# A change to a kernel

A Trainium2 kernel in raw Bass. Each change is traced through the code before it is run; then its result is given, and at the end why.

## The inputs

The reference program's inputs, by name, type and shape:

~~~text
x: float32 [32, 128, 128]
cond_1024: float32 [32, 128]
L0_cond_weight: float32 [128, 128]
L0_attn_W_qkv: float32 [128, 3072]
L0_attn_W_out: float32 [1024, 128]
L0_cond2_W_f: float32 [128, 128]
L0_cond2_b_f: float32 [128]
L0_cond2_W_i: float32 [128, 128]
L0_cond2_b_i: float32 [128]
L0_cond2_W_h: float32 [128, 128]
L0_cond2_b_h: float32 [128]
L0_ffn_cn_w1: float32 [128, 128]
L0_ffn_cn_b1: float32 [128]
L0_ffn_cn_w2: float32 [128, 64]
L0_ffn_cn_b2: float32 [64]
L0_ffn_cn_w3: float32 [64, 32]
L0_ffn_cn_b3: float32 [32]
L0_ffn_cn_w4: float32 [32, 1]
L0_ffn_cn_b4: float32 [1]
L0_ffn_gc_w1: float32 [128, 64]
L0_ffn_gc_b1: float32 [64]
L0_ffn_gc_w2: float32 [64, 32]
L0_ffn_gc_b2: float32 [32]
L0_ffn_gc_w3: float32 [32, 1]
L0_ffn_gc_b3: float32 [1]
L0_ffn_adaptive_range: float32 [1]
L1_cond_gate_w: float32 [384, 4]
L1_cond_gate_b: float32 [4]
L1_cond_time_w: float32 [128, 8]
L1_cond_time_b: float32 [8]
L1_cond_ew1: float32 [4, 128, 512]
L1_cond_eb1: float32 [4, 512]
L1_cond_ew2: float32 [4, 512, 128]
L1_cond_eb2: float32 [4, 128]
L1_cond_sw1: float32 [128, 512]
L1_cond_sb1: float32 [512]
L1_cond_sw2: float32 [512, 128]
L1_cond_sb2: float32 [128]
L1_attn_Wq: float32 [128, 128]
L1_attn_bq: float32 [128]
L1_attn_Wk: float32 [128, 128]
L1_attn_bk: float32 [128]
L1_attn_Wv: float32 [128, 128]
L1_attn_bv: float32 [128]
L1_attn_gamma: float32 [128]
L1_attn_beta: float32 [128]
L1_cond2_base_layer: float32 [128, 128]
L1_cond2_w1: float32 [128, 128]
L1_cond2_b1: float32 [128]
L1_cond2_w2: float32 [128, 2048]
L1_cond2_b2: float32 [2048]
L1_cond2_ln_g: float32 [128]
L1_cond2_ln_b: float32 [128]
L1_ffn_slot_init: float32 [64, 128]
L1_ffn_w1: float32 [256, 64]
L1_ffn_b1: float32 [64]
L1_ffn_w2: float32 [64, 64]
L1_ffn_b2: float32 [64]
L1_ffn_tau: float32 [1]
L1_ffn_Wih: float32 [384, 128]
L1_ffn_Whh: float32 [384, 128]
L1_ffn_bih: float32 [384]
L1_ffn_bhh: float32 [384]
L1_ffn_wq: float32 [128, 32]
L1_ffn_bq: float32 [32]
L1_ffn_wk: float32 [128, 32]
L1_ffn_bk: float32 [32]
L1_ffn_wv: float32 [128, 128]
L1_ffn_bv: float32 [128]
L1_ffn_ln_g: float32 [128]
L1_ffn_ln_b: float32 [128]
L1_ffn_wvp: float32 [128, 128]
L1_ffn_bvp: float32 [128]
L1_ffn_wo: float32 [128, 128]
L1_ffn_bo: float32 [128]
~~~

## The kernel

This version passes the check below. Parts that the changes do not touch are left out, as marked.

~~~python
from contextlib import ExitStack
import numpy as np
import concourse.bass as bass
from concourse import mybir
F32 = mybir.dt.float32
F32R = mybir.dt.float32r
BF16 = mybir.dt.bfloat16
ALU = mybir.AluOpType
ACTF = mybir.ActivationFunctionType
AX = mybir.AxisListType
B, T, D = 32, 128, 128
N = B * T
NEG = -1e30
COLS = [
    ("wqT", 1024), ("wkT", 1024), ("w0", 128), ("wv", 1024), ("wout", 1024),
    ("condT", 32), ("ident", 128), ("mask", 128),
    ("wfT", 128), ("wiT", 128), ("whT", 128), ("bf", 1), ("bi", 1), ("bh", 1),
    ("cw1", 128), ("cw2", 64), ("cw3", 64), ("cw4", 256), ("cb1", 1), ("cb2", 1), ("cb3", 1), ("cb4", 1),
    ("gw1", 64), ("gw2", 32), ("gw3", 128), ("gb1", 1), ("gb2", 1), ("gb3", 1), ("ar", 1), ("twist", 128),
    ("gatew", 12), ("gateb", 4), ("timew", 8), ("timeb", 8), ("lower", 16),
    ("ew1", 2048), ("eb1", 16), ("ew2", 2048), ("eb2", 4), ("sw1", 512), ("sb1", 4), ("sw2", 512), ("sb2", 1),
    ("aq", 128), ("bq", 1), ("ak", 128), ("bk", 1), ("av", 128), ("bv", 128), ("gamma", 1), ("beta", 1),
# ... lines 23 to 31 stand in the diff
    OFF[_n] = (_at, _c)
    _at += _c
WIDE = _at
FIRST = OFF["condT"][0]
class Queue:
    def __init__(self, eng, new_sem, name):
        self.eng, self.new_sem, self.name = eng, new_sem, name
        self.seen = {}
        self.stage("s0")
    def stage(self, label):
        self.sem = self.new_sem(f"{self.name}_{label}")
        self.n = 0
    def wait(self, toks):
        need = {}
        todo = list(toks)
        while todo:
            t = todo.pop()
            if t is None:
                continue
            if isinstance(t, list):
                todo += t
                continue
            s, v = t
            if v > need.get(id(s), (s, 0))[1]:
                need[id(s)] = (s, v)
        for k, (s, v) in need.items():
            if self.seen.get(k, 0) < v:
                self.eng.wait_ge(s, v)
                self.seen[k] = v
    def do(self, make, *toks, inc=True):
        self.wait(toks)
        ins = make(self.eng)
        if not inc:
            return None
        self.n += 1
        ins.then_inc(self.sem, 1)
        return (self.sem, self.n)
    def last(self):
        return (self.sem, self.n) if self.n else None
def build(nc, xT_d, w_d, out_d):
    ctx = ExitStack()
    with ctx:
# ... lines 74 to 77 left out
        PB = [ctx.enter_context(nc.psum_tensor(f"PB{i}", [128, 512], F32)) for i in range(8)]
        W = sb("W", [128, WIDE - FIRST])
        XF = sb("XF", [128, N])
        HF = sb("HF", [128, N])
        XT = sb("XT", [128, N])
# ... lines 83 to 86 left out
        def w(name, rows=128, a=0, b=None):
            o, c = OFF[name]
            b = c if b is None else b
            if o < FIRST:
                return W1[0:rows, o + a:o + b]
            return W[0:rows, o - FIRST + a:o - FIRST + b]
        used = [0]
        def sm(cols):
            a = used[0]
            used[0] += cols
            assert used[0] <= 1600
            return small[:, a:a + cols]
# ... lines 99 to 103 left out
        def ar(cols):
            a = area["a"]
            area["a"] += cols
            assert area["a"] <= area["cols"], area
            return area["AR"][:, a:a + cols]
# ... lines 109 to 117 left out
        engines = [pe, act, dve, pool]
        s_w = [new_sem(f"s_w{i}") for i in range(4)]
        s_x = [new_sem(f"s_x{i}") for i in range(4)]
        s_out = new_sem("s_out")
# ... lines 122 to 134 left out
        def barrier(label, cols, rcols=0):
            toks = [e.last() for e in engines]
            for e in engines:
                e.stage(label)
                e.wait(toks)
            scope.close()
            scratch(label, cols, rcols)
        CH = 8
        def cs(tile, c, n=512):
            return tile[:, c * n:(c + 1) * n]
        def v4(ap):
            return ap.rearrange("p (b t) -> p b t", b=4)
        ident = w("ident")
# ... lines 148 to 150 left out
        c_eps8, c_eps5, c_zero = sm(1), sm(1), sm(1)
# ... lines 152 to 154 left out
        ones = sm(128)
        t_ones = pool.do(lambda e: e.memset(ones, 1.0))
        AH, AL_ = rr(2048), rr(2048)
        VH, VL = rr(1024), rr(1024)
        t_A = []
        for s in range(2):
            for hf in range(2):
                k = 2 * s + hf
                for f in range(4):
                    fo = 4 * hf + f
# ... lines 165 to 167 left out
                al = AL_.rearrange("p (f s j) -> p f s j", f=8, s=2)[:, 4 * hf:4 * hf + 4, s, :]
                b3 = PB[k][:, :].rearrange("p (f j) -> p f j", f=4)
# ... lines 170 to 174 left out
        t2 = dve.do(lambda e: e.tensor_tensor(ys2, ysT, ysT, ALU.mult), t_ys)
# ... lines 176 to 181 left out
        UH, UL = [rr(256) for _ in range(2)], [rr(256) for _ in range(2)]
        KH = [rr(1024).rearrange("p (h b j) -> p h b j", h=4, b=2) for _ in range(3)]
        KL = [rr(1024).rearrange("p (h b j) -> p h b j", h=4, b=2) for _ in range(3)]
        VX = [ar(2080).rearrange("p (b v) -> p b v", b=2) for _ in range(2)]
        SS = [W1[:, i * 512:(i + 1) * 512] for i in range(4)]
        PT = [ar(512) for _ in range(2)]
# ... lines 188 to 191 left out
        FG, IG, SM = GS[:, 0:512], GS[:, 512:1024], GS[:, 1024:1536]
        ov = [pool.do(lambda e, i=i: e.memset(VX[i].rearrange("p b v -> p (b v)"), 1.0)) for i in range(2)]
# ... lines 194 to 199 left out
        tok_u, tok_k, tok_v = {}, {}, {}
        last_s, last_pv, u_readers = {}, {}, {}
        xs_r, uf_r = [None], [None]
        tok_x = {}
        def pair3(bank_ap, lh, ll, rh, rl, toks, inc=True):
# ... lines 205 to 247 left out
        k_max, k_exp, k_T, k_cp, k_pv, k_on, k_ot, k_otc, k_y = ({} for _ in range(9))
# ... lines 249 to 311 left out
        def gated(c):
# ... lines 313 to 337 left out
            tf = pool.do(lambda e: e.tensor_tensor(IG, IG, SM, ALU.mult), tr)
            ti = pool.do(lambda e: e.tensor_tensor(FG, FG, SM, ALU.mult), tr)
# ... lines 340 to 406 left out
        barrier("s3", 8192, 18432)
# ... lines 408 to 413 left out
        th = dve.do(lambda e: e.tensor_scalar(b4h, w("gb3"), 0.5, None, ALU.mult))
        th2 = dve.do(lambda e: e.tensor_scalar(b4h2, w("cb4"), 0.5, None, ALU.mult))
        t7 = dve.do(lambda e: e.tensor_scalar(ar07, w("ar"), 0.7, None, ALU.mult))
        t3_ = dve.do(lambda e: e.tensor_scalar(ar03, w("ar"), 0.3, None, ALU.mult))
        H1 = [ar(1024) for _ in range(4)]
# ... lines 419 to 421 left out
        fr = [pj_free.get(k) for k in range(8)]
        bk = [0]
        def nb():
            k = bk[0] % 8
            bk[0] += 1
            return k
# ... lines 428 to 453 left out
        def couple(p):
            S, Tw = cs(HF, p, 1024), cs(XT, p, 1024)
            upS, upT, r1 = [None, None], [None, None], None
            for y in range(3):
# ... lines 458 to 503 left out
                if y == 1:
                    tx = [pool.do(lambda e: e.tensor_tensor(cs(XF, 2 * p + s), cs(XF, 2 * p + s), cs(S, s), ALU.add), upS[s]) for s in range(2)]
# ... lines 506 to 516 left out
        for _ in range(3):
# ... lines 518 to 522 left out
        sc, tmod, lg, wbc, dg = sm(4), sm(8), sm(4), sm(128), sm(128)
        R = 32
        t_w = [None]
        def gates():
            ta = dve.do(lambda e: e.tensor_tensor(agg[:, 32:64], hs, psm, ALU.add), t_agg)
# ... lines 528 to 533 left out
            for j in range(3):
                tg = pe.do(lambda e: e.matmul(PB[p][0:32, 0:4], agg[:, 32 * j:32 * j + 32], w("gatew", 128, 4 * j, 4 * j + 4),
# ... lines 536 to 558 left out
            ta = dve.do(lambda e: e.tensor_tensor(c1, sA, sB, ALU.is_gt), t)
            tb = dve.do(lambda e: e.tensor_tensor(c2, sA, sB, ALU.is_equal), t)
            tb = dve.do(lambda e: e.tensor_tensor(cmp2[0:R, :], cmp2[0:R, :], w("lower", R), ALU.mult), tb)
# ... lines 562 to 587 left out
        gn, dn = [0], [0]
# ... lines 589 to 607 left out
        def down(c, x, k, i, toks):
# ... lines 609 to 625 left out
            b3 = bank.rearrange("p (b t) -> p b t", b=4)
# ... lines 627 to 660 left out
        live = []
        moe = None
        while live or starts:
# ... lines 664 to 673 left out
            for gnr in list(live):
                if next(gnr, "over") == "over":
                    live.remove(gnr)
            for _ in range(3 if left[0] < 4 else 1):
                if splits and len(starts) < 2:
                    hi, lo, src, k = splits.pop()
                    t_ws.append(split(cs(hi, k), cs(lo, k), cs(src, k)))
        barrier("s5", 11600, 12288)
# ... lines 682 to 688 stand in the diff
        GG = [ar(512) for _ in range(2)]
        XA = ar(256).rearrange("p (b r) -> p b r", r=8)
        XBP = [ar(128) for _ in range(2)]
        HX = ar(2048)
        ae, aeT, hT = ar(128), ar(32), ar(32)
        QH, QL, KH, KL = rr(512), rr(512), rr(512), rr(512)
# ... lines 695 to 700 stand in the diff
        mv, mhalf = sm(64), sm(4)
        t_half = pool.do(lambda e: e.memset(mhalf, -0.5))
        m3 = mv.rearrange("p (q s) -> p q s", s=2)
        bns = [sm(6) for _ in range(2)]
        s_q = [new_sem(f"s_q{i}") for i in range(2)]
        s_k = [new_sem(f"s_k{i}") for i in range(2)]
        sp = Queue(nc.sync, new_sem, "sp")
# ... lines 708 to 710 left out
        tok_q, tok_k, tok_v, tok_m, tok_x2 = {}, {}, {}, {}, {}
        last_s, last_pv, last_ks, x2_r, v_r = {}, {}, {}, {}, {}
        r_parts = {"q": None, "k": None, "QT": None, "KT": None, "KMB": None}
        def spread(hi, lo, order, dst, s, toks, c):
            sp.wait([toks])
            for g in range(4):
                for rep in range(3):
                    src = (hi, lo)[order[rep]]
                    nc.sync.dma_start(dst[32 * rep:32 * rep + 32, g * 512:(g + 1) * 512].bitcast(F32), src[32 * g:32 * g + 32, :].bitcast(F32)).then_inc(s, 16)
            return (s, 16 * 12 * (c // 2 + 1))
        def proj5(c):
# ... lines 722 to 726 left out
            th = dve.do(lambda e: e.tensor_scalar(QH, QT, nisq8, None, ALU.mult), t, r_parts["q"])
# ... lines 728 to 738 left out
            th = dve.do(lambda e: e.tensor_copy(KH, KT), t, r_parts["k"])
# ... lines 740 to 747 left out
            pj_free[k] = tok_x2[c] = act.do(lambda e: e.activation(X2[i], bank[:, :], ACTF.Copy), tp, x2_r.get(c - 2))
            yield
            t = dve.do(lambda e: e.tensor_reduce(xsum[:, 4 * c:4 * c + 4], v4(X2[i]), AX.X, ALU.add), tok_x2[c])
            ta = dve.do(lambda e: e.tensor_scalar(qm[:, 4 * c:4 * c + 4], xsum[:, 4 * c:4 * c + 4], 0.0, None, ALU.not_equal), t)
            tok_m[c] = dve.do(lambda e: e.tensor_scalar(iqm[:, 4 * c:4 * c + 4], qm[:, 4 * c:4 * c + 4], -1.0, 1.0, ALU.mult, ALU.add), ta)
            yield
        def projv(q):
            c = q // 4
# ... lines 756 to 764 stand in the diff
        U = len(units)
        k_max, k_exp, k_T, k_cp, k_S, k_ks = ({} for _ in range(6))
        bank_free, bn_r, ln_w, ln_free = {}, {}, {}, {}
        def b_K(u):
            q, g = units[u]
            c, b = q // 4, q % 4
            last_ks[c] = k_ks[u] = pool.do(lambda e: e.tensor_tensor(
                KS[u % 4][0:96, :, :], KR[c % 2][0:96, g * 512 + b * 128:g * 512 + (b + 1) * 128].unsqueeze(1).broadcast_to([96, 4, 128]),
# ... lines 773 to 790 left out
        def b_T(u):
            bank, r = PB[4], u % 4
            for h in range(4):
                t = pe.do(lambda e: e.transpose(bank[:, h * 128:(h + 1) * 128], SS[r][:, h * 128:(h + 1) * 128], ident),
                          k_exp[u], k_cp.get(u - 1), inc=h == 3)
            k_T[u] = t
            k_cp[u] = act.do(lambda e: e.activation(PT[u % 2], bank[:, :], ACTF.Copy), t, k_pv.get(u - 2))
        def b_PV(u):
            q, g = units[u]
            c, b = q // 4, q % 4
# ... lines 801 to 808 stand in the diff
            c, b = q // 4, q % 4
            o3 = PB[2 + q % 2][:, 0:144].rearrange("p (h v) -> p h v", h=16)
            r = rc[q % 2]
            sl = cs(LN[c % 2], b, 128)
            t = dve.do(lambda e: e.tensor_scalar(r.unsqueeze(2), o3[:, :, 8:9], iqm[:, q:q + 1], None, ALU.add), last_pv[q], tok_m[c])
            t = dve.do(lambda e: e.reciprocal(r, r), t)
            t = dve.do(lambda e: e.tensor_scalar(r, r, qm[:, q:q + 1], None, ALU.mult), t)
            bank_free[q] = t = dve.do(lambda e: e.tensor_tensor(sl.rearrange("p (h v) -> p h v", h=16), o3[:, :, 0:8],
# ... lines 817 to 822 left out
        def adapt():
            st6, mv6, r6 = sm(6), sm(2), sm(1)
            tz = pool.do(lambda e: e.memset(HX, 0.0))
# ... lines 826 to 858 left out
        def finish(c):
            q0 = 4 * c
            bn = [bn_r[q0 + b] for b in range(4)]
            t_r = pool.do(lambda e: e.tensor_scalar(rstd[:, q0:q0 + 4].unsqueeze(2), m3[:, q0:q0 + 4, 1:2], 1e-8, None, ALU.add), bn)
            t_r = pool.do(lambda e: e.tensor_tensor(rstd[:, q0:q0 + 4], rstd[:, q0:q0 + 4], mhalf, ALU.pow), t_r, t_half)
            t_b = pool.do(lambda e: e.tensor_scalar(cs(XF, c), cs(XF, c), w("beta"), None, ALU.add))
            yield
            for b in range(4):
# ... lines 867 to 877 stand in the diff
                tp = pe.do(lambda e: e.transpose(bank[:, b * 128:(b + 1) * 128], XF[:, (q0 + b) * 128:(q0 + b + 1) * 128], ident), t, pj_free[k], inc=b == 3)
            pj_free[k] = tx3[c] = act.do(lambda e: e.activation(cs(XT, c), bank[:, :], ACTF.Copy), tp)
            yield
            hh, i = c // 4, c % 2
            bank, k = pj()
            tp = pe.do(lambda e: e.matmul(bank[:, :], XA[:, 16 * hh:16 * hh + 16, :].rearrange("p b r -> p (b r)"), cs(XF, c), start=True, stop=True),
                       t_xa, t, pj_free[k])
# ... lines 885 to 890 stand in the diff
            r_gg[c] = tp = pe.do(lambda e: e.matmul(bank[:, :], XBP[hh], GG[i], start=False, stop=True), tg, t_xb)
            pj_free[k] = tx4[c] = dve.do(lambda e: e.tensor_tensor(cs(HF, c), cs(XF, c), bank[:, :], ALU.add), tp, v_r[c])
            yield
        th_hx = adapt()
        for _ in proj5(0):
# ... lines 896 to 900 left out
        for s in range(U + 6):
# ... lines 902 to 920 left out
            if s >= 7 and (s - 4) % 4 == 3 and (s - 4) // 4 < 32:
                q = (s - 4) // 4
                b_N(q)
                if q % 4 == 3:
                    fill.append(finish(q // 4))
            while fill and next(fill[0], "over") == "over":
                fill.pop(0)
# ... lines 928 to 1116 stand in the diff
    wide = np.zeros((128, WIDE), f)
    def put(name, a):
        o, c = OFF[name]
        a = np.asarray(a)
        assert a.shape[1] == c, (name, a.shape)
        wide[0:a.shape[0], o:o + c] = a
    def col(name, a):
        put(name, np.asarray(a).reshape(-1, 1))
    def row(name, a, rows=128):
        a = np.asarray(a).reshape(1, -1)
        put(name, np.broadcast_to(a, (rows, a.shape[1])))
# ... lines 1128 to 1146 left out
    both = np.zeros((128, 64), f)
# ... lines 1148 to 1150 left out
    both = np.zeros((64, 256), f)
# ... lines 1152 to 1155 left out
    col("cb2", np.tile(np.asarray(inp["L0_ffn_cn_b2"]), 2))
    col("cb3", np.tile(np.asarray(inp["L0_ffn_cn_b3"]), 2))
# ... lines 1158 to 1202 left out
    put("lw2b", w2[1].reshape(128, 1024))
    b2 = np.asarray(inp["L1_cond2_b2"]).reshape(2, 128, 8)
    put("lb2a", b2[0])
    put("lb2b", np.tile(b2[1].T, (16, 1)))
    put("base", inp["L1_cond2_base_layer"])
    put("bm16", (np.arange(128)[:, None] // 8 == np.arange(16)[None, :]).astype(f))
    w1 = np.asarray(inp["L1_ffn_w1"])
# ... lines 1210 to 1217 stand in the diff
    put("bih", np.asarray(inp["L1_ffn_bih"]).reshape(3, 128).T)
    put("bhh", np.asarray(inp["L1_ffn_bhh"]).reshape(3, 128).T)
    put("slotT", np.asarray(inp["L1_ffn_slot_init"]).T)
    put("fwq", inp["L1_ffn_wq"])
    col("fbq", inp["L1_ffn_bq"])
    put("fwk", inp["L1_ffn_wk"])
# ... lines 1224 to 1236 stand in the diff
    import concourse.bacc as _bacc
    from concourse.bass_utils import run_bass_kernel_spmd as _run
    nc = _bacc.Bacc("TRN2", target_bir_lowering=False, num_devices=1)
    arrays = pack(inputs)
    aps = [nc.dram_tensor(n, a.shape, F32, kind="ExternalInput").ap() for n, a in arrays.items()]
    out = nc.dram_tensor("out_0", (B, T, D), F32, kind="ExternalOutput").ap()
# ... lines 1243 to 1245 left out
~~~

## The check

Each version is built for the chip and then run in the instruction-level simulator with its race detector on. The run must end, and the outputs must be finite and agree with the reference within bounds. A version can fail by a data race, a semaphore race, a deadlock, NaN or inf, wrong values, a read of memory that it has not written, or a refusal by the build. The simulator fills memory that was never written with NaN and refuses most reads of bytes that still belong to an earlier tile.

## Change 1, to the kernel above

~~~diff
--- before.py
+++ after.py
@@ -23,9 +23,9 @@
     ("hm", 4),
     ("cond", 128), ("lng", 128), ("lnb", 128), ("lw1", 128), ("lb1", 1), ("lw2a", 1024), ("lw2b", 1024),
     ("lb2a", 8), ("lb2b", 128), ("base", 128), ("bm16", 16),
-    ("fw1a", 64), ("fw1b", 64), ("fb1", 1), ("fw2", 64), ("fb2", 64), ("tau", 1), ("wihT", 384), ("whhT", 384),
+    ("fw1a", 64), ("fw1b", 64), ("fb1", 1), ("fw2", 64), ("tau", 1), ("wihT", 384), ("whhT", 384),
     ("bih", 3), ("bhh", 3), ("slotT", 64), ("fwq", 32), ("fbq", 1), ("fwk", 32), ("fbk", 1), ("fwv", 128),
-    ("fbv", 128), ("flng", 128), ("flnb", 128), ("wvp", 128), ("bvp", 1), ("wo", 128), ("bo", 128), ("pmask", 128),
+    ("fbv", 128), ("flng", 1), ("flnb", 1), ("wvpT", 128), ("bvp", 1), ("wo", 128), ("bo", 128), ("pmask", 128),
 ]
 OFF, _at = {}, 0
 for _n, _c in COLS:
@@ -682,7 +682,7 @@
         QT, KT, KMB = ar(512), ar(512), ar(512)
         X2 = [ar(512) for _ in range(2)]
         VT = [ar(128) for _ in range(2)]
-        VY = [ar(144) for _ in range(3)]
+        VY = [ar(272) for _ in range(3)]
         SS = [ar(512) for _ in range(4)]
         PT = [ar(512) for _ in range(2)]
         LN = [ar(512) for _ in range(2)]
@@ -695,6 +695,7 @@
         QS = [rr(2048) for _ in range(2)]
         KR = [rr(2048) for _ in range(2)]
         KS = [rr(512).rearrange("p (h j) -> p h j", h=4) for _ in range(4)]
+        ov = [pool.do(lambda e, i=i: e.memset(VY[i], 0.0)) for i in range(3)]
         mx = [sm(4) for _ in range(4)]
         rc = [sm(16) for _ in range(2)]
         xsum, qm, iqm, rstd = sm(32), sm(32), sm(32), sm(32)
@@ -756,9 +757,9 @@
             bank, k = pj()
             v_r[c] = tp = pe.do(lambda e: e.matmul(bank[:, 0:128], HF[:, q * 128:(q + 1) * 128], w("av"), start=True, stop=True), pj_free[k])
             pj_free[k] = t = dve.do(lambda e: e.tensor_tensor(VT[q % 2], bank[:, 0:128], w("bv"), ALU.add), tp, tok_v.get(q - 2))
-            vv = VY[q % 3].rearrange("p (h v) -> p h v", v=9)
+            vv = VY[q % 3][:, 0:144].rearrange("p (h v) -> p h v", v=9)
             ta = dve.do(lambda e: e.tensor_scalar(vv[:, :, 0:8], VT[q % 2].rearrange("p (h v) -> p h v", v=8), 0.0,
-                                                  qm[:, q:q + 1], ALU.max, ALU.mult), t, tok_m[c], last_pv.get(q - 3))
+                                                  qm[:, q:q + 1], ALU.max, ALU.mult), t, tok_m[c], ov[q % 3], last_pv.get(q - 3))
             tok_v[q] = [ta, dve.do(lambda e: e.tensor_copy(vv[:, :, 8:9], qm[:, q:q + 1].unsqueeze(1).broadcast_to([128, 16, 1])),
                                    tok_m[c], last_pv.get(q - 3))]
         units = [(q, g) for q in range(32) for g in range(4)]
@@ -801,8 +802,8 @@
             bank = PB[2 + q % 2]
             for h in range(4):
                 o = 9 * (4 * g + h)
-                t = pe.do(lambda e: e.matmul(bank[:, o:o + 9], PT[u % 2][:, h * 128:(h + 1) * 128], VY[q % 3][:, o:o + 9], start=True, stop=True),
-                          k_cp[u], tok_v[q], bank_free.get(q - 2), inc=h == 3)
+                t = pe.do(lambda e: e.matmul(bank[:, o:o + 128], PT[u % 2][:, h * 128:(h + 1) * 128], VY[q % 3][:, o:o + 128], start=True, stop=True),
+                          k_cp[u], tok_v[q], ov[q % 3], bank_free.get(q - 2), inc=h == 3)
             k_pv[u] = t
             last_pv[q] = t
         def b_N(q):
@@ -867,11 +868,13 @@
                 sl = cs(LN[c % 2], b, 128)
                 t = dve.do(lambda e: e.tensor_scalar(sl, sl, m3[:, q0 + b, 0:1], rstd[:, q0 + b:q0 + b + 1], ALU.subtract, ALU.mult), t_r, bn)
             yield
+            yield
             bank, k = pj()
             for b in range(4):
                 tp = pe.do(lambda e: e.transpose(bank[:, b * 128:(b + 1) * 128], cs(LN[c % 2], b, 128), ident), t, pj_free[k], inc=b == 3)
             ln_free[c] = tp
             pj_free[k] = t = dve.do(lambda e: e.scalar_tensor_tensor(cs(XF, c), bank[:, :], w("gamma"), cs(XF, c), ALU.mult, ALU.add), tp, t_b)
+            yield
             yield
             bank, k = pj()
             for b in range(4):
@@ -885,6 +888,7 @@
             pj_free[k] = tg = dve.do(lambda e: e.tensor_tensor(v4(GG[i]), v4(bank[:, :]),
                                                                w("bm16", 128, 4 * (c % 4), 4 * (c % 4) + 4).unsqueeze(2).broadcast_to([128, 4, 128]), ALU.mult),
                                      tp, r_gg.get(c - 2))
+            yield
             yield
             bank, k = pj()
             pe.do(lambda e: e.matmul(bank[:, :], w("base"), cs(XF, c), start=True, stop=False), pj_free[k], inc=False)
@@ -928,189 +932,234 @@
         for f in fill:
             for _ in f:
                 pass
-        barrier("s7", 19200)
-        smean, b1e, tinv, b2s = sm(1), sm(1), sm(1), sm(64)
+        barrier("s7", 25600)
+        fr = [None] * 8
+        bk = [0]
+        H1all = ar(4096)
+        H1 = [cs(H1all, c) for c in range(8)]
+        AL = ar(2048)
+        ATT = ar(2048)
+        XTM = ar(32 * 129).rearrange("p (q d) -> p q d", d=129)
+        LG = [ar(256) for _ in range(2)]
+        MR = [ar(256) for _ in range(2)]
+        hn, wvo, bvo = ar(64), ar(128), ar(128)
+        tiles = [[ar(512) for _ in range(5)] for _ in range(4)]
+        smean, b1e, tinv, br, bz, nq = sm(1), sm(1), sm(1), sm(1), sm(1), sm(1)
+        m8 = [sm(32) for _ in range(2)]
+        sums = [sm(4) for _ in range(2)]
+        t_h1 = pool.do(lambda e: e.memset(H1all[64:65, :], 1.0))
+        t_one = pool.do(lambda e: e.memset(XTM[:, :, 128:129], 1.0), t_h1)
+        t_bo = [pool.do(lambda e, c=c: e.tensor_tensor(v4(cs(XT, c)), v4(cs(XT, c)), w("bo").unsqueeze(1).broadcast_to([128, 4, 128]), ALU.add))
+                for c in range(CH)]
         t = dve.do(lambda e: e.tensor_reduce(smean, w("slotT"), AX.X, ALU.add))
         t = dve.do(lambda e: e.tensor_scalar(smean, smean, 1.0 / 64, None, ALU.mult), t)
-        t = pe.do(lambda e: e.matmul(PB[7][0:64, 0:1], w("fw1b"), smean, start=True, stop=True), t)
-        t_b1 = dve.do(lambda e: e.tensor_tensor(b1e[0:64, :], PB[7][0:64, 0:1], w("fb1", 64), ALU.add), t)
-        ta = dve.do(lambda e: e.tensor_scalar(tinv, w("tau"), -1.0, None, ALU.mult))
-        ta = dve.do(lambda e: e.tensor_tensor(tinv, tinv, w("tau"), ALU.max), ta)
-        ta = dve.do(lambda e: e.tensor_scalar(tinv, tinv, 0.1, None, ALU.add), ta)
-        t_ti = dve.do(lambda e: e.reciprocal(tinv, tinv), ta)
-        AL = ar(2048)
-        XTM = ar(4096)
-        H1 = [ar(512) for _ in range(2)]
-        LG = [ar(256) for _ in range(2)]
-        MR = [ar(256) for _ in range(2)]
-        m8 = [sm(32) for _ in range(2)]
-        sums = [sm(4) for _ in range(2)]
-        r_h, r_lg, fr7, txm, tal = [None, None], [None, None], [t_b1] * 8, {}, {}
+        k = nb()
+        t = pe.do(lambda e: e.matmul(PB[k][0:64, 0:1], w("fw1b"), smean, start=True, stop=True), t)
+        fr[k] = t_b1 = dve.do(lambda e: e.tensor_tensor(b1e[0:64, :], PB[k][0:64, 0:1], w("fb1", 64), ALU.add), t)
+        th1 = []
         for c in range(CH):
+            k = nb()
+            tp = pe.do(lambda e: e.matmul(PB[k][0:64, :], w("fw1a"), cs(HF, c), start=True, stop=True), fr[k])
+            fr[k] = t = act.do(lambda e: e.activation(H1[c][0:64, :], PB[k][0:64, :], ACTF.Gelu, bias=b1e[0:64, :]), tp, t_b1)
+            th1.append(t)
+        t = dve.do(lambda e: e.tensor_scalar(tinv, w("tau"), -1.0, None, ALU.mult))
+        t = dve.do(lambda e: e.tensor_tensor(tinv, tinv, w("tau"), ALU.max), t)
+        t = dve.do(lambda e: e.tensor_scalar(tinv, tinv, 0.1, None, ALU.add), t)
+        t_ti = dve.do(lambda e: e.reciprocal(tinv, tinv), t)
+        bih, bhh = w("bih"), w("bhh")
+        t_bs = []
+        for dst, g in ((br, 0), (bz, 1)):
+            t = dve.do(lambda e: e.tensor_tensor(dst, bih[:, g:g + 1], bhh[:, g:g + 1], ALU.add))
+            t_bs.append(dve.do(lambda e: e.tensor_scalar(dst, dst, 0.5, None, ALU.mult), t))
+        sc7 = float(32.0 ** -0.5)
+        t_nq = dve.do(lambda e: e.tensor_scalar(nq, w("fbq"), -sc7, None, ALU.mult))
+        k = nb()
+        tp = pe.do(lambda e: e.matmul(PB[k][:, 0:64], w("whhT", 128, 256, 384), w("slotT"), start=True, stop=True), fr[k])
+        fr[k] = t_hn = dve.do(lambda e: e.tensor_scalar(hn, PB[k][:, 0:64], bhh[:, 2:3], 0.5, ALU.add, ALU.mult), tp)
+        k = nb()
+        tp = pe.do(lambda e: e.matmul(PB[k][:, 0:128], w("wvpT"), w("wo"), start=True, stop=True), fr[k], inc=False)
+        tp = pe.do(lambda e: e.matmul(PB[k][:, 128:256], w("bvp").broadcast_to([128, 128]), w("wo"), start=True, stop=True))
+        t_vo = act.do(lambda e: e.activation(wvo, PB[k][:, 0:128], ACTF.Copy), tp)
+        fr[k] = t_bvo = dve.do(lambda e: e.tensor_copy(bvo, PB[k][:, 128:256]), tp, t_vo)
+        txm, tal, tatt = {}, {}, {}
+        r_lg, r_mr, r_m8 = [None, None], [None, None], [None, None]
+        def b4(ap):
+            return ap.rearrange("p (b s) -> p b s", b=4)
+        def route(c):
             i = c % 2
-            k = 4 * i
-            tp = pe.do(lambda e: e.matmul(PB[k][0:64, :], w("fw1a"), cs(HF, c), start=True, stop=True), fr7[k])
-            fr7[k] = th = act.do(lambda e: e.activation(H1[i][0:64, :], PB[k][0:64, :], ACTF.Gelu, bias=b1e[0:64, :]), tp, t_b1, r_h[i])
+            k = nb()
             for b in range(4):
-                r_h[i] = tp = pe.do(lambda e: e.matmul(PB[k + 1][:, b * 64:(b + 1) * 64], H1[i][0:64, b * 128:(b + 1) * 128], w("fw2", 64), start=True, stop=True),
-                                    th, fr7[k + 1], inc=b == 3)
-            l3 = LG[i].rearrange("p (b s) -> p b s", b=4)
-            fr7[k + 1] = t = dve.do(lambda e: e.tensor_tensor(l3, PB[k + 1][:, 0:256].rearrange("p (b s) -> p b s", b=4),
-                                                     w("fb2").unsqueeze(1).broadcast_to([128, 4, 64]), ALU.add), tp, r_lg[i])
-            t = dve.do(lambda e: e.tensor_scalar(LG[i], LG[i], tinv, None, ALU.mult), t, t_ti)
-            tq = []
+                tl = pe.do(lambda e: e.matmul(PB[k][:, b * 64:(b + 1) * 64], H1[c][0:65, b * 128:(b + 1) * 128], w("fw2", 65), start=True, stop=True),
+                           th1[c], t_h1, fr[k], inc=b == 3)
+            lg = PB[k][:, 0:256]
+            kx = nb()
+            for b in range(4):
+                q = 4 * c + b
+                tp = pe.do(lambda e: e.transpose(PB[kx][:, b * 128:(b + 1) * 128], HF[:, q * 128:(q + 1) * 128], ident), fr[kx], inc=b == 3)
+            fr[kx] = txm[c] = act.do(lambda e: e.activation(XTM[:, 4 * c:4 * c + 4, 0:128], v4(PB[kx][:, :]), ACTF.Copy), tp)
+            tq = [dve.do(lambda e: e.max(m8[i][:, 8 * b:8 * b + 8], lg[:, b * 64:(b + 1) * 64]), tl, r_m8[i]) for b in range(4)]
+            top = b4(m8[i])[:, :, 0:1].broadcast_to([128, 4, 64])
+            t2 = dve.do(lambda e: e.tensor_tensor(b4(LG[i]), b4(lg), top, ALU.subtract), tq, r_lg[i])
             for b in range(4):
                 sl = slice(b * 64, (b + 1) * 64)
-                t8 = dve.do(lambda e: e.max(m8[i][:, 8 * b:8 * b + 8], LG[i][:, sl]), t, r_lg[i])
-                tq.append(t8)
+                tr = dve.do(lambda e: e.match_replace(out=MR[i][:, sl], in_to_replace=m8[i][:, 8 * b:8 * b + 8], in_values=lg[:, sl], imm_value=-3.0e38),
+                            tq[b], r_mr[i])
+            r_m8[i] = [t2, tr]
+            fr[k] = t = dve.do(lambda e: e.tensor_tensor(MR[i], MR[i], lg, ALU.not_equal), tr)
+            t2 = act.do(lambda e: e.activation(LG[i], LG[i], ACTF.Exp, scale=tinv), t2, t_ti)
+            yield
             for b in range(4):
                 sl = slice(b * 64, (b + 1) * 64)
-                tr = dve.do(lambda e: e.match_replace(out=MR[i][:, sl], in_to_replace=m8[i][:, 8 * b:8 * b + 8], in_values=LG[i][:, sl], imm_value=-3.0e38), tq[b])
-            t = dve.do(lambda e: e.tensor_tensor(MR[i], MR[i], LG[i], ALU.not_equal), tr)
-            t8 = m8[i].rearrange("p (b e) -> p b e", b=4)[:, :, 0:1].broadcast_to([128, 4, 64])
-            t2 = dve.do(lambda e: e.tensor_tensor(l3, l3, t8, ALU.subtract), t)
-            t2 = act.do(lambda e: e.activation(LG[i], LG[i], ACTF.Exp), t2)
-            t = pool.do(lambda e: e.tensor_tensor(LG[i], LG[i], MR[i], ALU.mult), t2)
-            t = dve.do(lambda e: e.tensor_reduce(sums[i], l3, AX.X, ALU.add), t)
-            t = dve.do(lambda e: e.reciprocal(sums[i], sums[i]), t)
-            r_lg[i] = tal[c] = dve.do(lambda e: e.tensor_tensor(AL[:, c * 256:(c + 1) * 256].rearrange("p (b s) -> p b s", b=4), l3,
-                                                       sums[i].unsqueeze(2).broadcast_to([128, 4, 64]), ALU.mult), t)
-            for b in range(4):
-                q = 4 * c + b
-                tp = pe.do(lambda e: e.transpose(PB[k + 2][:, b * 128:(b + 1) * 128], HF[:, q * 128:(q + 1) * 128], ident), fr7[k + 2], inc=b == 3)
-            fr7[k + 2] = txm[c] = act.do(lambda e: e.activation(cs(XTM, c), PB[k + 2][:, :], ACTF.Copy), tp)
-        barrier_toks = [e.last() for e in engines]
-        SI, GI, SN = HF[:, 0:2048], HF[:, 2048:4096], ar(2048)
-        RG = ar(2048)
-        ghT = ar(192).rearrange("p (g s) -> p g s", g=3)
-        on_ = ones
-        k = 0
-        for g in range(3):
-            tp = pe.do(lambda e: e.matmul(PB[7][:, g * 64:(g + 1) * 64], w("whhT", 128, g * 128, (g + 1) * 128), w("slotT"), start=True, stop=True), fr7[7], inc=g == 2)
-        for g in range(3):
-            t_gh = dve.do(lambda e: e.tensor_scalar(ghT[:, g, :], PB[7][:, g * 64:(g + 1) * 64], w("bhh", 128, g, g + 1), None, ALU.add), tp)
-        bih_g = w("bih")
-        fr7 = [barrier_toks] * 8
-        tsi = {}
-        for c in range(4):
-            k = 2 * (c % 2)
-            for b in range(8):
-                q = 8 * c + b
-                tp = pe.do(lambda e: e.matmul(PB[k][:, b * 64:(b + 1) * 64], XTM[:, q * 128:(q + 1) * 128], AL[:, q * 64:(q + 1) * 64], start=True, stop=True),
-                           fr7[k], inc=b == 7)
-            tp2 = pe.do(lambda e: e.matmul(PB[k + 1][:, :], on_, cs(AL, c), start=True, stop=True), fr7[k + 1])
-            t = act.do(lambda e: e.activation(cs(RG, c), PB[k + 1][:, :], ACTF.Ln, bias=c_eps8), tp2)
-            fr7[k + 1] = t
-            t = act.do(lambda e: e.activation(cs(RG, c), cs(RG, c), ACTF.Exp, scale=-1.0), t)
-            fr7[k] = tsi[c] = dve.do(lambda e: e.tensor_tensor(cs(SI, c), PB[k][:, :], cs(RG, c), ALU.mult), tp, t, barrier_toks)
+                o = c * 256 + b * 64
+                ta = dve.do(lambda e: e.tensor_tensor_reduce(AL[:, o:o + 64], LG[i][:, sl], MR[i][:, sl], 1.0, 0.0, ALU.mult, ALU.add,
+                                                             sums[i][:, b:b + 1]), t2, t)
+            r_lg[i] = r_mr[i] = ta
+            t = dve.do(lambda e: e.reciprocal(sums[i], sums[i]), ta)
+            al = AL[:, c * 256:(c + 1) * 256]
+            tal[c] = dve.do(lambda e: e.tensor_tensor(b4(al), b4(al), sums[i].unsqueeze(2).broadcast_to([128, 4, 64]), ALU.mult), t)
+            yield
+            k = nb()
+            for p in range(2):
+                tp = pe.do(lambda e: e.transpose(PB[k][:, p * 128:(p + 1) * 128], al[:, p * 128:(p + 1) * 128], ident), tal[c], fr[k], inc=p == 1)
+            fr[k] = tatt[c] = act.do(lambda e: e.activation(ATT[:, c * 256:(c + 1) * 256], PB[k][:, 0:256], ACTF.Copy), tp)
         def v8(ap):
             return ap.rearrange("p (b s) -> p b s", b=8)
-        tsn = {}
-        for c in range(4):
-            def gate(g, k):
-                return pe.do(lambda e: e.matmul(PB[k][:, :], w("wihT", 128, g * 128, (g + 1) * 128), cs(SI, c), start=True, stop=True), tsi[c], fr7[k])
-            def ghb(g):
-                return ghT[:, g, :].unsqueeze(1).broadcast_to([128, 8, 64])
-            tr = gate(0, 4)
-            fr7[4] = t = dve.do(lambda e: e.tensor_tensor(v8(cs(RG, c)), v8(PB[4][:, :]), ghb(0), ALU.add), tr, t_gh, tsi[c])
-            t_r = act.do(lambda e: e.activation(cs(RG, c), cs(RG, c), ACTF.Sigmoid, bias=bih_g[:, 0:1]), t)
-            tz = gate(1, 5)
-            fr7[5] = t = dve.do(lambda e: e.tensor_tensor(v8(cs(GI, c)), v8(PB[5][:, :]), ghb(1), ALU.add), tz, barrier_toks)
-            t_z = act.do(lambda e: e.activation(cs(GI, c), cs(GI, c), ACTF.Sigmoid, bias=bih_g[:, 1:2]), t)
-            tn = gate(2, 6)
-            t = dve.do(lambda e: e.tensor_tensor(v8(cs(RG, c)), v8(cs(RG, c)), ghb(2), ALU.mult), t_r)
-            fr7[6] = t = dve.do(lambda e: e.tensor_tensor(cs(RG, c), cs(RG, c), PB[6][:, :], ALU.add), t, tn)
-            t_n = act.do(lambda e: e.activation(cs(RG, c), cs(RG, c), ACTF.Tanh, bias=bih_g[:, 2:3]), t)
-            t = dve.do(lambda e: e.tensor_tensor(v8(cs(SN, c)), w("slotT").unsqueeze(1).broadcast_to([128, 8, 64]), v8(cs(RG, c)), ALU.subtract), t_n)
-            t = dve.do(lambda e: e.tensor_tensor(cs(SN, c), cs(SN, c), cs(GI, c), ALU.mult), t, t_z)
-            tsn[c] = dve.do(lambda e: e.tensor_tensor(cs(SN, c), cs(SN, c), cs(RG, c), ALU.add), t)
-        QS, KS = ar(512), ar(512)
-        VS = ar(2048)
-        P7 = ar(512)
-        PT7 = ar(512)
-        Y7 = ar(512)
-        YN = SI
-        SV = GI
-        AT = RG
-        sc7 = float(32.0 ** -0.5)
-        mx7, sm7 = sm(4), sm(4)
-        bn7, mv7, rs7 = sm(24), sm(8), sm(4)
-        t_prev = [e.last() for e in engines]
-        fr7 = [t_prev] * 8
-        tyn = {}
-        pm = w("pmask").unsqueeze(1).broadcast_to([128, 4, 128])
-        for c in range(4):
-            tp = pe.do(lambda e: e.matmul(PB[0][0:32, :], w("fwq"), cs(SN, c), start=True, stop=True), fr7[0], tsn[c])
-            fr7[0] = tq = dve.do(lambda e: e.tensor_scalar(QS[0:32, :], PB[0][0:32, :], w("fbq", 32), sc7, ALU.add, ALU.mult), tp)
-            tp = pe.do(lambda e: e.matmul(PB[1][0:32, :], w("fwk"), cs(SN, c), start=True, stop=True), fr7[1])
-            fr7[1] = tk = dve.do(lambda e: e.tensor_scalar(KS[0:32, :], PB[1][0:32, :], w("fbk", 32), None, ALU.add), tp)
+        sp.stage("s7")
+        pm = w("pmask")
+        def slots(n):
+            ra, rb = route(2 * n), route(2 * n + 1)
+            next(ra)
+            yield
+            next(rb)
+            next(ra)
+            yield
+            next(rb)
+            next(ra, None)
+            yield
+            next(rb, None)
+            T2, T3, SN, VV, VS = tiles[n]
+            SI, T1 = cs(HF, 2 * n), cs(HF, 2 * n + 1)
+            hf_free = [txm[2 * n], txm[2 * n + 1], th1[2 * n], th1[2 * n + 1]]
+            dn, mx7, sm7, rs7, bn7, mv7 = sm(4), sm(4), sm(4), sm(4), sm(24), sm(8)
+            pairs = [slice(p * 128, (p + 1) * 128) for p in range(4)]
+            ts = []
+            for hf in range(2):
+                k = nb()
+                for p in range(2):
+                    for hh in range(2):
+                        q = 8 * n + 4 * hf + 2 * p + hh
+                        tp = pe.do(lambda e: e.matmul(PB[k][64 * hh:64 * hh + 64, 129 * p:129 * p + 129], AL[:, q * 64:(q + 1) * 64], XTM[:, q, :],
+                                                      start=True, stop=True), tal[q // 4], txm[q // 4], t_one, fr[k], inc=(p, hh) == (1, 1))
+                b3 = PB[k][:, 0:258].rearrange("p (q d) -> p q d", d=129)
+                d2 = dn[:, 2 * hf:2 * hf + 2]
+                t = dve.do(lambda e: e.tensor_scalar(d2.unsqueeze(2), b3[:, :, 128:129], 1e-8, None, ALU.add), tp)
+                t = dve.do(lambda e: e.reciprocal(d2, d2), t)
+                fr[k] = t = dve.do(lambda e: e.tensor_tensor(T2[:, 256 * hf:256 * hf + 256].rearrange("p (q d) -> p q d", d=128), b3[:, :, 0:128],
+                                                             d2.unsqueeze(2).broadcast_to([128, 2, 128]), ALU.mult), t)
+                ts.append(t)
+            yield
+            k = nb()
             for p in range(4):
-                sl = slice(p * 128, (p + 1) * 128)
-                tp = pe.do(lambda e: e.matmul(PB[2][:, sl], cs(SN, c)[:, sl], w("fwv"), start=True, stop=True), fr7[2], inc=p == 3)
-            fr7[2] = tv = dve.do(lambda e: e.tensor_tensor(v4(cs(VS, c)), v4(PB[2][:, :]), w("fbv").unsqueeze(1).broadcast_to([128, 4, 128]), ALU.add), tp)
+                tp = pe.do(lambda e: e.transpose(PB[k][:, pairs[p]], T2[:, pairs[p]], ident), ts[p // 2], fr[k], inc=p == 3)
+            fr[k] = t = act.do(lambda e: e.activation(SI, PB[k][:, :], ACTF.Copy), tp, hf_free)
+            yield
+            tg = []
+            sb_ = w("slotT").unsqueeze(1).broadcast_to([128, 8, 64])
+            for g, dst, bias in ((0, T1, br), (1, T2, bz)):
+                k = nb()
+                pe.do(lambda e: e.matmul(PB[k][:, :], w("wihT", 128, g * 128, (g + 1) * 128), SI, start=True, stop=False), t, fr[k], inc=False)
+                tp = pe.do(lambda e: e.matmul(v8(PB[k][:, :]), w("whhT", 128, g * 128, (g + 1) * 128), sb_, start=False, stop=True))
+                fr[k] = ta = act.do(lambda e: e.activation(dst, PB[k][:, :], ACTF.Tanh, bias=bias, scale=0.5), tp, t_bs, hf_free)
+                tg.append(ta)
+            k = nb()
+            tp = pe.do(lambda e: e.matmul(PB[k][:, :], w("wihT", 128, 256, 384), SI, start=True, stop=True), fr[k])
+            yield
+            t = dve.do(lambda e: e.scalar_tensor_tensor(v8(T1), v8(T1), 1.0, hn.unsqueeze(1).broadcast_to([128, 8, 64]), ALU.add, ALU.mult), tg[0], t_hn)
+            fr[k] = t = dve.do(lambda e: e.tensor_tensor(T1, T1, PB[k][:, :], ALU.add), t, tp)
+            tn = act.do(lambda e: e.activation(T3, T1, ACTF.Tanh, bias=bih[:, 2:3]), t)
+            yield
+            t = dve.do(lambda e: e.tensor_tensor(v8(SN), sb_, v8(T3), ALU.subtract), tn)
+            t = dve.do(lambda e: e.scalar_tensor_tensor(SN, T2, 1.0, SN, ALU.add, ALU.mult), t, tg[1])
+            tsn = dve.do(lambda e: e.scalar_tensor_tensor(SN, SN, 0.5, T3, ALU.mult, ALU.add), t)
+            yield
+            k = nb()
+            tp = pe.do(lambda e: e.matmul(PB[k][0:32, :], w("fwq"), SN, start=True, stop=True), fr[k], tsn)
+            fr[k] = tq = act.do(lambda e: e.activation(T1[0:32, :], PB[k][0:32, :], ACTF.Identity, bias=nq[0:32, :], scale=-sc7), tp, t_nq, tn)
+            k = nb()
+            tp = pe.do(lambda e: e.matmul(PB[k][0:32, :], w("fwk"), SN, start=True, stop=True), fr[k])
+            fr[k] = tk = act.do(lambda e: e.activation(T2[0:32, :], PB[k][0:32, :], ACTF.Identity, bias=w("fbk", 32)), tp, tsn)
+            kv = nb()
             for p in range(4):
-                sl = slice(p * 128, (p + 1) * 128)
-                tp = pe.do(lambda e: e.matmul(PB[3][:, sl], QS[0:32, sl], KS[0:32, sl], start=True, stop=True), fr7[3], tq, tk, inc=p == 3)
-            t = fr7[3] = dve.do(lambda e: e.tensor_tensor(v4(P7), v4(PB[3][:, :]), pm, ALU.add), tp)
-            t = dve.do(lambda e: e.tensor_reduce(mx7, v4(P7), AX.X, ALU.max), t)
-            t = dve.do(lambda e: e.tensor_tensor(v4(P7), v4(P7), mx7.unsqueeze(2).broadcast_to([128, 4, 128]), ALU.subtract), t)
-            t = act.do(lambda e: e.activation(P7, P7, ACTF.Exp), t)
-            t = dve.do(lambda e: e.tensor_reduce(sm7, v4(P7), AX.X, ALU.add), t)
-            t = dve.do(lambda e: e.reciprocal(sm7, sm7), t)
-            t = dve.do(lambda e: e.tensor_tensor(v4(P7), v4(P7), sm7.unsqueeze(2).broadcast_to([128, 4, 128]), ALU.mult), t)
+                tv = pe.do(lambda e: e.matmul(PB[kv][:, pairs[p]], SN[:, pairs[p]], w("fwv"), start=True, stop=True), fr[kv], inc=p == 3)
+            fr[kv] = tv = dve.do(lambda e: e.tensor_tensor(v4(VV), v4(PB[kv][:, :]), w("fbv").unsqueeze(1).broadcast_to([128, 4, 128]), ALU.add), tv)
+            yield
+            k = nb()
             for p in range(4):
-                sl = slice(p * 128, (p + 1) * 128)
-                tp = pe.do(lambda e: e.transpose(PB[4][:, sl], P7[:, sl], ident), t, fr7[4], inc=p == 3)
-            fr7[4] = t = act.do(lambda e: e.activation(PT7, PB[4][:, :], ACTF.Copy), tp)
+                tp = pe.do(lambda e: e.matmul(PB[k][:, pairs[p]], T1[0:32, pairs[p]], T2[0:32, pairs[p]], start=True, stop=True), fr[k], tq, tk, inc=p == 3)
+            te = []
             for p in range(4):
-                sl = slice(p * 128, (p + 1) * 128)
-                pe.do(lambda e: e.matmul(PB[5][:, sl], cs(SN, c)[:, sl], ident, start=True, stop=False), fr7[5], inc=False)
-                tp = pe.do(lambda e: e.matmul(PB[5][:, sl], PT7[:, sl], cs(VS, c)[:, sl], start=False, stop=True), t, tv, inc=p == 3)
-            fr7[5] = t = dve.do(lambda e: e.tensor_copy(Y7, PB[5][:, :]), tp)
+                fr[k] = t = dve.do(lambda e: e.tensor_tensor_reduce(T3[:, pairs[p]], PB[k][:, pairs[p]], pm, 1.0, 3.0e38, ALU.add, ALU.min, mx7[:, p:p + 1]), tp, tsn)
+                te.append(act.do(lambda e: e.activation(T3[:, pairs[p]], T3[:, pairs[p]], ACTF.Exp, bias=mx7[:, p:p + 1], scale=-1.0,
+                                                        accum_out=sm7[:, p:p + 1]), t))
+            yield
+            k = nb()
             for p in range(4):
-                sl = slice(p * 128, (p + 1) * 128)
-                tb = dve.do(lambda e: e.bn_stats(bn7[:, 6 * p:6 * p + 6], Y7[:, sl]), t)
-                tb = dve.do(lambda e: e.bn_aggr(mv7[:, 2 * p:2 * p + 2], bn7[:, 6 * p:6 * p + 6]), tb)
-            t = act.do(lambda e: e.activation(rs7.unsqueeze(2), mv7.rearrange("p (q s) -> p q s", s=2)[:, :, 1:2], ACTF.Sqrt, bias=c_eps5), tb)
-            t = dve.do(lambda e: e.reciprocal(rs7, rs7), t)
+                tp = pe.do(lambda e: e.transpose(PB[k][:, pairs[p]], T3[:, pairs[p]], ident), te, fr[k], inc=p == 3)
+            fr[k] = t = act.do(lambda e: e.activation(SI, PB[k][:, :], ACTF.Copy), tp)
+            k = nb()
             for p in range(4):
-                sl = slice(p * 128, (p + 1) * 128)
-                tn = dve.do(lambda e: e.tensor_scalar(Y7[:, sl], Y7[:, sl], mv7[:, 2 * p:2 * p + 1], rs7[:, p:p + 1], ALU.subtract, ALU.mult), t)
-            t = dve.do(lambda e: e.tensor_tensor(v4(Y7), v4(Y7), w("flng").unsqueeze(1).broadcast_to([128, 4, 128]), ALU.mult), tn)
-            t = dve.do(lambda e: e.tensor_tensor(v4(Y7), v4(Y7), w("flnb").unsqueeze(1).broadcast_to([128, 4, 128]), ALU.add), t)
+                ty = pe.do(lambda e: e.transpose(PB[k][:, pairs[p]], SN[:, pairs[p]], ident), fr[k], inc=p == 3)
+            fr[k] = ty = act.do(lambda e: e.activation(T1, PB[k][:, :], ACTF.Copy), ty, tp)
+            tr = dve.do(lambda e: e.reciprocal(sm7, sm7), te)
+            yield
+            k = nb()
             for p in range(4):
-                sl = slice(p * 128, (p + 1) * 128)
-                tp = pe.do(lambda e: e.transpose(PB[6][:, sl], Y7[:, sl], ident), t, fr7[6], inc=p == 3)
-            fr7[6] = t = act.do(lambda e: e.activation(cs(YN, c), PB[6][:, :], ACTF.Copy), tp, tsn[c])
-            tp = pe.do(lambda e: e.matmul(PB[7][:, :], w("wvp"), cs(YN, c), start=True, stop=True), t, fr7[7])
-            fr7[7] = t = dve.do(lambda e: e.tensor_scalar(cs(SV, c), PB[7][:, :], w("bvp"), None, ALU.add), tp)
+                tp = pe.do(lambda e: e.matmul(PB[k][:, pairs[p]], SI[:, pairs[p]], VV[:, pairs[p]], start=True, stop=True), t, tv, fr[k], inc=p == 3)
+            tb = []
             for p in range(4):
-                sl = slice(p * 128, (p + 1) * 128)
-                tp = pe.do(lambda e: e.matmul(PB[0][:, sl], cs(SV, c)[:, sl], w("wo"), start=True, stop=True), t, fr7[0], inc=p == 3)
-            fr7[0] = tyn[c] = act.do(lambda e: e.activation(cs(VS, c), PB[0][:, :], ACTF.Copy), tp)
-        ATT = [ar(512) for _ in range(2)]
-        r_at, fo = [None, None], [[e.last() for e in engines]] * 8
-        s_toks = []
-        for c in range(CH):
-            i = c % 2
-            k = 2 * i
-            for p in range(2):
-                m = 2 * c + p
-                tp = pe.do(lambda e: e.transpose(PB[k][:, p * 128:(p + 1) * 128], AL[:, m * 128:(m + 1) * 128], ident), fo[k], inc=p == 1)
-            fo[k] = ta = act.do(lambda e: e.activation(ATT[i][:, 0:256], PB[k][:, 0:256], ACTF.Copy), tp, r_at[i])
-            for p in range(2):
+                fr[k] = t = dve.do(lambda e: e.scalar_tensor_tensor(T1[:, pairs[p]], PB[k][:, pairs[p]], sm7[:, p:p + 1], T1[:, pairs[p]], ALU.mult, ALU.add), tp, tr, ty)
+                t = dve.do(lambda e: e.bn_stats(bn7[:, 6 * p:6 * p + 6], T1[:, pairs[p]]), t)
+                tb.append(dve.do(lambda e: e.bn_aggr(mv7[:, 2 * p:2 * p + 2], bn7[:, 6 * p:6 * p + 6]), t))
+            t = pool.do(lambda e: e.tensor_scalar(rs7.unsqueeze(2), mv7.rearrange("p (q s) -> p q s", s=2)[:, :, 1:2], 1e-5, None, ALU.add), tb)
+            t = pool.do(lambda e: e.tensor_tensor(rs7, rs7, mhalf, ALU.pow), t)
+            yield
+            for p in range(4):
+                tl = dve.do(lambda e: e.tensor_scalar(T1[:, pairs[p]], T1[:, pairs[p]], mv7[:, 2 * p:2 * p + 1], rs7[:, p:p + 1], ALU.subtract, ALU.mult), t, tb)
+            k = nb()
+            for p in range(4):
+                tp = pe.do(lambda e: e.transpose(PB[k][:, pairs[p]], T1[:, pairs[p]], ident), tl, fr[k], inc=p == 3)
+            fr[k] = t = act.do(lambda e: e.activation(T2, PB[k][:, :], ACTF.Identity, bias=w("flnb"), scale=w("flng")), tp)
+            yield
+            k = nb()
+            for p in range(4):
+                tp = pe.do(lambda e: e.matmul(PB[k][:, pairs[p]], T2[:, pairs[p]], wvo, start=True, stop=True), t, t_vo, fr[k], inc=p == 3)
+            fr[k] = t = dve.do(lambda e: e.tensor_tensor(v4(VS), v4(PB[k][:, :]), bvo.unsqueeze(1).broadcast_to([128, 4, 128]), ALU.add), tp, t_bvo)
+            yield
+            for c in (2 * n, 2 * n + 1):
+                ks = [nb(), nb()]
+                for p in range(2):
+                    for hh in range(2):
+                        m = 2 * c + p
+                        ml = pairs[m % 4]
+                        tp = pe.do(lambda e: e.matmul(PB[ks[hh]][:, p * 128:(p + 1) * 128], ATT[64 * hh:64 * hh + 64, m * 128:(m + 1) * 128],
+                                                      VS[64 * hh:64 * hh + 64, ml], start=True, stop=True),
+                                   t, tatt[c], fr[ks[0]], fr[ks[1]], inc=(p, hh) == (1, 1))
+                x4 = cs(XT, c).rearrange("p (q hh t) -> p q hh t", q=2, hh=2)
+                tx = []
                 for hh in range(2):
-                    m = 2 * c + p
-                    r_at[i] = tp = pe.do(lambda e: e.matmul(PB[k + 1 + 4 * hh][:, p * 128:(p + 1) * 128], ATT[i][64 * hh:64 * hh + 64, p * 128:(p + 1) * 128],
-                                                   VS[64 * hh:64 * hh + 64, m * 128:(m + 1) * 128], start=True, stop=True),
-                                         ta, tyn[c // 2], fo[k + 1], fo[k + 5], inc=(p, hh) == (1, 1))
-            x4 = cs(XT, c).rearrange("p (q hh t) -> p q hh t", q=2, hh=2)
-            for hh in range(2):
-                fo[k + 1 + 4 * hh] = t = dve.do(lambda e: e.tensor_tensor(x4[:, :, hh, :], x4[:, :, hh, :],
-                                                            PB[k + 1 + 4 * hh][:, 0:256].rearrange("p (q t) -> p q t", q=2), ALU.add), tp)
-            t = pool.do(lambda e: e.tensor_tensor(v4(cs(XT, c)), v4(cs(XT, c)), w("bo").unsqueeze(1).broadcast_to([128, 4, 128]), ALU.add), t)
-            nc.sync.wait_ge(t[0], t[1])
-            nc.sync.dma_start(out_d[4 * c:4 * c + 4, :, :].rearrange("b t d -> t b d"), v4(cs(XT, c))).then_inc(s_out, 16)
+                    fr[ks[hh]] = ta = dve.do(lambda e: e.tensor_tensor(x4[:, :, hh, :], x4[:, :, hh, :],
+                                                                       PB[ks[hh]][:, 0:256].rearrange("p (q t) -> p q t", q=2), ALU.add), tp, t_bo[c])
+                    tx.append(ta)
+                sp.wait([tx])
+                nc.sync.dma_start(out_d[4 * c:4 * c + 4, :, :].rearrange("b t d -> t b d"), v4(cs(XT, c))).then_inc(s_out, 16)
+                yield
+        starts, live = [slots(n) for n in range(4)], []
+        while starts or live:
+            if starts:
+                live.append(starts.pop(0))
+            for gnr in list(live):
+                if next(gnr, "over") == "over":
+                    live.remove(gnr)
         nc.sync.wait_ge(s_out, 16 * CH)
 def pack(inp):
     f = np.float32
@@ -1210,8 +1259,7 @@
     put("fw1a", w1[:128])
     put("fw1b", w1[128:])
     col("fb1", inp["L1_ffn_b1"])
-    put("fw2", inp["L1_ffn_w2"])
-    row("fb2", inp["L1_ffn_b2"])
+    put("fw2", np.concatenate([np.asarray(inp["L1_ffn_w2"]), np.asarray(inp["L1_ffn_b2"]).reshape(1, 64)]))
     row("tau", inp["L1_ffn_tau"])
     put("wihT", np.asarray(inp["L1_ffn_Wih"]).T)
     put("whhT", np.asarray(inp["L1_ffn_Whh"]).T)
@@ -1224,13 +1272,13 @@
     col("fbk", inp["L1_ffn_bk"])
     put("fwv", inp["L1_ffn_wv"])
     row("fbv", inp["L1_ffn_bv"])
-    row("flng", inp["L1_ffn_ln_g"])
-    row("flnb", inp["L1_ffn_ln_b"])
-    put("wvp", inp["L1_ffn_wvp"])
+    col("flng", inp["L1_ffn_ln_g"])
+    col("flnb", inp["L1_ffn_ln_b"])
+    put("wvpT", np.asarray(inp["L1_ffn_wvp"]).T)
     col("bvp", inp["L1_ffn_bvp"])
     put("wo", inp["L1_ffn_wo"])
     row("bo", inp["L1_ffn_bo"])
-    put("pmask", np.where(i // 64 == j // 64, f(0), f(NEG)))
+    put("pmask", np.where(i // 64 == j // 64, f(0), f(-NEG)))
     xT = np.ascontiguousarray(np.asarray(inp["x"]).reshape(N, D).T)
     return {"in_xT": xT, "in_w": wide}
 def kernel(**inputs):
~~~

### Trace

1. Hunks in order.
 - COLS: `fb2` goes, `flng`/`flnb` shrink to 1 column, and `wvp` becomes `wvpT`.
 - `VY`: 144 to 272 columns.
 - `ov`: new pool memsets of `VY`.
 - `projv`: the view is cut to 0:144 and waits on `ov`.
 - `b_PV`: windows grow from 9 to 128 columns of `PB[2+q%2]`.
 - `finish`: three extra `yield`s.
 - s7: rewritten as `route`/`slots` generators over eight rotating banks `nb()`/`fr`.
 - `pack`: `fw2` gains a 65th row, LN weights become columns, `wvp` is transposed, and `pmask` changes sign.

2. Space. W loses 64+127+127 = 318 columns, so the static part shrinks.
 The printed s5 `ar` columns are 1536+1024+256+816+2048+1024+1024+1024+256+256+2048+192 = 11504, against 11600. Any `ar` call in unprinted lines cannot be counted.
 s7 takes 4096+2048+2048+4128+512+512+320+10240 = 23904, against 25600. The s3 stage already held 8192+18432 = 26624 columns, so 25600 is no new peak if both areas are 4-byte.
 `sm` in s7 grows from 183 to 270 columns; the running total under 1600 is partly unprinted.

3. Does the 128-wide PV window spoil other heads? `o = 9 * (4 * g + h)` gives 0, 9, …, 135, and 135+128 = 263, inside both `VY`'s 272 and the bank's 512 columns.
 Head 0 writes 0:128, head 1 writes 9:137, head 15 writes 135:263. Each later head starts 9 columns further on and overwrites the surplus, so column block h is written last by head h. Units run g = 0..3 for one q, and the Trainium skill's TensorE page says MATMULs complete in program order.
 Every one has `start=True`, which clears bits but not data, so block h survives. `b_N` reads 0:144 after `last_pv[q]`, when all sixteen are done.

4. Who writes `VY` columns 144:272? Only `ov[i]`, with 0.0. PV waits on `ov[q % 3]`. The first `tensor_scalar` waits on it too, and the following `tensor_copy` is behind that wait on the DVE queue. Reuse three q later still waits on `last_pv.get(q - 3)`. No NaN gets in.

5. Extra `yield`s in `finish`: can LN be overwritten? `finish(c)` joins `fill` after `b_N(4c+3)`, and `b_N(4c+8)`, the next writer of `LN[c%2]`, comes 20 trips later. `ln_free[c]` is set on about the fourth resume. The other generators in `fill` and their enqueue trips are unprinted, so backlog cannot be fully counted; the printed spacing leaves room. No `pj` bank is held across an added `yield`, since `pj_free[k]` is stored before each.

6. s7 start. `nb` reads the `bk` variable of `build`, which is rebound to `[0]`, and `fr` is fresh after the barrier.
 Row 64 of `H1all` is set to 1 by the pool, and rows 0:64 come from ACT. The logits matmul uses 65 rows and waits on both `th1[c]` and `t_h1`. `fw2`'s packed row 64 is b2, so the bias is kept.
 In the `wvo`/`bvo` bank, ACT reads first and DVE waits on `t_vo`, so there is no two-engine collision.

7. `route` buffers `LG`, `MR`, `m8` and `sums` have two slots. Gen 1's first segment (c=2, slot 0) runs in pass 2 after gen 0's second segment, which has set `r_lg[0] = r_mr[0] = ta`.
 But `sums[0]` is read later, by `tal[0]`: is its rewrite ordered? The rewrite waits on `t`, c=2's `not_equal`, whose DVE count is above `tal[0]`'s on the same counter. That wait covers it.
 The logit bank is released at `not_equal`, the last DVE reader.

8. Does a bank come round while held across a `yield`? Only the third gate matmul does this: `tp` is issued, then `yield`, then `fr[k]` is set.
 `nb` calls per segment are 2,2,1,3,1,3,0,0,3,1,2,1,1,1,2,2.
 - Gen 0, pass 6: gen 1 seg 5, gen 2 seg 4, gen 3 seg 3 make 1+3+1 = 5.
 - Gen 1: 1+3+0 = 4.
 - Gen 2: 1+3+0 = 4.
 - Gen 3: 1+3+0 = 4.
 Reuse needs eight further calls. The bank is safe.

9. Slot sums. `PB[k][64*hh:64*hh+64, 129*p:129*p+129]` uses start partitions 0 and 64, legal column tiles, and ends at column 258. Different column tiles may share a bank per the Trainium skill's PSUM page. Column 128 is the ones column (`t_one`), so it holds the alpha sum; with 1e-8 added and inverted it matches the old Ln/Exp form. After the transpose, batch index 4hf+2p+hh lands at columns 64 times that index, in order.

10. HF is reused as `SI` and `T1`. Its readers are the `fw1a` matmuls (behind `th1`) and the XTM transposes (behind `txm`); `hf_free` names all four tokens for these chunks. Later rewrites: `T1` as q waits on `tn`, `T2` as k waits on `tsn`, `SI` as P transposed waits on a later PE token than the gates, and `T1` as SN transposed waits on `ty, tp`, after the scores matmul. Each closes on a token.

11. Arithmetic. sigmoid(x) = 0.5(tanh(x/2)+1): `br`, `bz` and `hn` carry the 0.5, and SN = 0.5(T2+1)(h-n)+n.
 The scores are negated by `scale=-sc7` and `nq`; `pmask` is +1e30 off-block; the minimum equals minus the maximum, and `scale=-1.0` restores exp(s-max). The start value 3.0e38 does not bind, provided `tensor_tensor_reduce` takes its arguments in the printed order; the Trainium skill does not say.
 wvpT transposed times wo is wvp·wo, and bvp broadcast gives bvp·wo in every row. `mhalf` was set in s5 in `small` and persists.

12. Output. Row tiles hh = 0 and 1 go to separate banks `ks[0]` and `ks[1]`, which satisfies the row-tile rule here, and both `fr` entries are waited on. `m % 4` picks pairs 0..3 for c = 2n, 2n+1. The XT add waits on `t_bo[c]`, and each DMA waits on both adds. `s_out` reaches 128 once and is waited on only at the total.

13. No certain fault emerges. The riskiest new access is the third gate's bank held over a `yield`, closed by the count of at most five `nb()` calls before `fr[k]` is stored. What remains is the `fill` pacing and the `ar` and `sm` totals in unprinted lines. The forecast is that the check is passed.

Verdict before the run: it passes the check (chance of passing: 75 in 100).

### Result

The version passed the check.

## Why change 1 passed

A near version failed with a data race:

~~~text
RaceCondition: Serialization hazard (Pool instruction with Q7 core 0 writing SBUF partitions 64-79 then Pool instruction with Q7 core 4 writing SBUF partitions 64-79): the earlier instruction is Pool instruction #364 and engine Pool is only synchronized with Pool instructions through #356 when the current instruction issues; two Q7 cores both reading, or both writing, the same 16 SBUF partitions at the same time can corrupt data and hang the Pool engine (seen on trn2 hardware). Make the Pool engine wait for the earlier instruction's completion before it issues the current one.
Earlier instruction:
[cut]
~~~

From that version to this one:

~~~diff
--- before.py
+++ after.py
@@ -936,5 +936,6 @@
         fr = [None] * 8
         bk = [0]
-        H1 = [ar(512) for _ in range(8)]
+        H1all = ar(4096)
+        H1 = [cs(H1all, c) for c in range(8)]
         AL = ar(2048)
         ATT = ar(2048)
@@ -947,6 +948,6 @@
         m8 = [sm(32) for _ in range(2)]
         sums = [sm(4) for _ in range(2)]
-        t_h1 = [pool.do(lambda e, c=c: e.memset(H1[c][64:65, :], 1.0)) for c in range(8)]
-        t_one = pool.do(lambda e: e.memset(XTM[:, :, 128:129], 1.0))
+        t_h1 = pool.do(lambda e: e.memset(H1all[64:65, :], 1.0))
+        t_one = pool.do(lambda e: e.memset(XTM[:, :, 128:129], 1.0), t_h1)
         t_bo = [pool.do(lambda e, c=c: e.tensor_tensor(v4(cs(XT, c)), v4(cs(XT, c)), w("bo").unsqueeze(1).broadcast_to([128, 4, 128]), ALU.add))
                 for c in range(CH)]
@@ -990,5 +991,5 @@
             for b in range(4):
                 tl = pe.do(lambda e: e.matmul(PB[k][:, b * 64:(b + 1) * 64], H1[c][0:65, b * 128:(b + 1) * 128], w("fw2", 65), start=True, stop=True),
-                           th1[c], t_h1[c], fr[k], inc=b == 3)
+                           th1[c], t_h1, fr[k], inc=b == 3)
             lg = PB[k][:, 0:256]
             kx = nb()
~~~

The change could most easily have broken on the Pool queue at the start of s7. A memset of `H1all[64:65, :]` starts at partition 64, so by the message's counting Q7 core 0 serves partitions 64-79. A Pool instruction over all 128 partitions has core 4 on those same partitions. Both write there, and program order on Pool does not order the cores.

The line that keeps it right is `t_one = pool.do(lambda e: e.memset(XTM[:, :, 128:129], 1.0), t_h1)`. The token `t_h1` makes Pool wait for the one-row memset's completion before it issues the 128-partition memset. The later `t_bo` adds start at partition 0 and come behind that wait.

The near version had eight memsets of `H1[c][64:65, :]` and then the `XTM` memset with no token. Its message names core 0 writing 64-79, then core 4 writing 64-79, with Pool synchronized only through #356 while the earlier instruction is #364. The pair is likely the last of the eight memsets and the `XTM` memset; the text is cut. The eight became one memset, so one token covers it. The deciding rule, two cores both writing the same 16 partitions, comes from the message; the GPSIMD page supports that consecutive Pool instructions are no barrier.

On a chip. No chip run of this version is shown, and a pass in the simulator leaves that open.

The trace in hindsight. The outcome was right, but the deciding risk was never examined. Step 6 meets the memset, "Row 64 of `H1all` is set to 1 by the pool", and checks only its PE reader; the `t_h1` token on `t_one`, which orders Pool against Pool, goes unmentioned.

Step 13 is false in "The riskiest new access is the third gate's bank": the riskiest is the partition-64 memset followed by a 128-partition Pool write.

The bank count of step 8, 5, 4, 4 and 4 further calls, is right, and so are the 263 columns of step 3 and the 23904 of step 2.

Steps 2 and 5 rested on left-out lines, and step 11 on a guessed argument order of `tensor_tensor_reduce`; the build settles the `ar` and `sm` totals of step 2, and the pass settles the rest for the simulator only.

To carry over. When a change adds a Pool instruction whose operand starts at a partition other than 0, count its Q7 cores from that start and check it against the Pool instructions before and after it in which another core also reads, or also writes, the same 16 partitions: Pool must know the earlier one of the two complete, by a wait or an explicit drain, before it issues the later one.
